# A change to a kernel

A Trainium2 kernel in raw Bass. Each change is traced through the code before it is run; then its result is given, and at the end why.

## The inputs

From the reference program:

~~~python
kernel_name = 'mk_xattn_ffn_d1_seqx_r4_8e6f6d'
~~~

The reference program's inputs, by name, type and shape:

~~~text
x: float32 [2, 1024, 256]
ctx_1024: float32 [2, 77, 256]
L0_xattn_W: float32 [256, 256]
L0_xattn_b: float32 [256]
L0_ffn_wf: float32 [256, 256]
L0_ffn_uf: float32 [256, 256]
L0_ffn_bf: float32 [256]
L0_ffn_wi: float32 [256, 256]
L0_ffn_ui: float32 [256, 256]
L0_ffn_bi: float32 [256]
L0_ffn_wc: float32 [256, 256]
L0_ffn_uc: float32 [256, 256]
L0_ffn_bc: float32 [256]
L0_ffn_wo: float32 [256, 256]
L0_ffn_uo: float32 [256, 256]
L0_ffn_bo: float32 [256]
L0_ffn_in_c: float32 [256]
~~~

## The kernel

This version passes the check below. Lines that stand in the diff are not repeated here, as marked.

~~~python
from contextlib import ExitStack
import concourse.bass as bass
from concourse import mybir
F32 = mybir.dt.float32
F32R = mybir.dt.float32r
ALU = mybir.AluOpType
ACT = mybir.ActivationFunctionType
AX = mybir.AxisListType
P = 128
STEPS, ROWS, D = 2, 1024, 256
KEYS = 77
KC = D // P
GROUPS = 2
SLAB = ROWS // GROUPS
TILES = SLAB // P
SLABS = GROUPS * STEPS
# ... lines 17 to 22 stand in the diff
    with ExitStack() as ctx:
        def sb(name, shape, dt=F32):
            return ctx.enter_context(nc.sbuf_tensor(name, shape, dt))
        def psum(name):
            return ctx.enter_context(nc.psum_tensor(name, [P, 512], F32))
        def sem(name):
            return ctx.enter_context(nc.semaphore(name))
        X = sb("X", [P, SLABS, TILES, D])
        XT = sb("XT", [P, 2, KC, SLAB])
        CW = sb("CW", [P, KC, D + STEPS * KEYS])
        W = sb("W", [P, KC, HEAD + 1, D])
# ... lines 34 to 47 stand in the diff
        T_T = sb("T_T", [P, KC, STEPS * KEYS])
        Tc_T = sb("Tc_T", [P, KC, STEPS * KEYS])
        T_rows = sb("T_rows", [KEYS, STEPS, D])
        bias0 = sb("bias0", [P, GATES * KC])
        bias1 = sb("bias1", [P, GATES * KC])
        bias_u = sb("bias_u", [P, GATES * KC])
        st1 = sb("st1", [P, SLABS, TILES, 6])
        mv1 = sb("mv1", [P, SLABS, TILES, 2])
        ve1 = sb("ve1", [P, SLABS, TILES])
        rstd1 = sb("rstd1", [P, SLABS, TILES])
        st2 = sb("st2", [P, SLABS, TILES, 6])
        mv2 = sb("mv2", [P, SLABS, TILES, 2])
        ve2 = sb("ve2", [P, SLABS, TILES])
        rstd2 = sb("rstd2", [P, SLABS, TILES])
        row_max = sb("row_max", [P, SLABS, TILES])
        exp_bias = sb("exp_bias", [P, SLABS, TILES])
        row_sum = sb("row_sum", [P, SLABS, TILES])
        row_rec = sb("row_rec", [P, SLABS, TILES])
        probs = sb("probs", [P, SLABS, TILES, KEYS])
        probs_n = sb("probs_n", [P, SLABS, TILES, KEYS])
        probs_T = sb("probs_T", [KEYS, 2, SLAB])
        H = sb("H", [P, 2, TILES, D])
        HT_hi = sb("HT_hi", [P, SLABS, KC, SLAB], F32R)
        HT_lo = sb("HT_lo", [P, SLABS, KC, SLAB], F32R)
        gate = sb("gate", [P, GATES, KC, SLAB])
        keep = sb("keep", [P, KC, SLAB])
        add = sb("add", [P, KC, SLAB])
# ... lines 75 to 86 stand in the diff
        stored = [sem(f"stored{j}") for j in range(TILES)]
# ... lines 88 to 101 stand in the diff
        s_trows = sem("s_trows")
        s_tc = sem("s_tc")
        s_trc = sem("s_trc")
        s_bps = sem("s_bps")
        s_bu = sem("s_bu")
        s_bias = sem("s_bias")
        s_st1, s_mv1, s_ve1, s_rstd1 = (sem(n) for n in ("s_st1", "s_mv1", "s_ve1", "s_rstd1"))
        s_scores = sem("s_scores")
        s_max = sem("s_max")
        s_ebias = sem("s_ebias")
        s_exp = sem("s_exp")
        s_rec = sem("s_rec")
        s_pn = sem("s_pn")
        s_pT = sem("s_pT")
        s_pTc = sem("s_pTc")
        s_att = sem("s_att")
        s_x1 = sem("s_x1")
        s_st2, s_mv2, s_ve2, s_rstd2 = (sem(n) for n in ("s_st2", "s_mv2", "s_ve2", "s_rstd2"))
        s_h = sem("s_h")
        s_hT = sem("s_hT")
        s_hhi = sem("s_hhi")
        s_hlo = sem("s_hlo")
        s_ring = sem("s_ring")
        s_act = sem("s_act")
        s_keep = sem("s_keep")
        s_add = sem("s_add")
# ... lines 128 to 136 stand in the diff
        @block.sync
        def _(sp):
            sp.dma_start(CW[:], ctx_w).then_inc(l_cw, 16)
            sp.dma_start(vec[:], vecs).then_inc(l_vec, 16)
            def load_slab(s):
                if s >= 2:
                    sp.wait_ge(s_scores, s - 1)
                sp.dma_start(XT[:, s % 2], xT[:, s]).then_inc(l_xT[s], 16)
                g, t = s // STEPS, s % STEPS
# ... lines 146 to 159 stand in the diff
                    sp.wait_ge(s_y, g * TILES + j + 1)
                    rows = out[:, g * SLAB:(g + 1) * SLAB, :].rearrange("t (p j) d -> p j t d", j=TILES)
                    sp.dma_start(rows[:, j], X[:, STEPS * g:STEPS * (g + 1), j]).then_inc(stored[j], 16)
            for j in range(TILES):
# ... lines 164 to 179 stand in the diff
                pool.wait_ge(s_ve1, s + 1)
                nc.gpsimd.tensor_tensor(rstd1[:, s], ve1[:, s], neg_half[:], ALU.pow).then_inc(s_rstd1, 1)
            def deviation2(s):
                pool.wait_ge(s_mv2, TILES * (s + 1))
# ... lines 184 to 209 stand in the diff
            nc.scalar.activation(warm[:], warm[:], ACT.Exp).then_inc(s_warm, 1)
            def exponentials(s):
                act.wait_ge(s_ebias, s + 1)
                for j in range(TILES):
                    e = nc.scalar.activation(probs[:, s, j], p_scores[:, j * KEYS:(j + 1) * KEYS], ACT.Exp,
                                             bias=exp_bias[:, s, j:j + 1], scale=rstd1[:, s, j:j + 1],
                                             accum_out=row_sum[:, s, j:j + 1])
                    e.then_inc(s_exp, 1)
            def probs_T_copy(s):
                act.wait_ge(s_pT, s + 1)
                if s >= 2:
                    act.wait_ge(s_att, 2 * (s - 1))
                nc.scalar.copy(probs_T[:, s % 2], p_probsT[0:KEYS, :]).then_inc(s_pTc, 1)
            def h_hi(s):
                for k in range(KC):
                    act.wait_ge(s_hT, KC * s + k + 1)
                    nc.scalar.copy(HT_hi[:, s, k], p_slab[k][:]).then_inc(s_hhi, 1)
            def gate_tanh(g, t, i):
                n = first["gates", g, t] + i
                oc, q = gate_of(i)
                act.wait_ge(s_ring, n + 1)
                if (t, i) == (0, 0):
                    act.wait_ge(s_bias, 4)
                if (g, t) != (0, 0):
                    act.wait_ge(s_keep, 4 * g + 2 * t + oc - 1)
                    act.wait_ge(s_add, 4 * g + 2 * t + oc - 1)
                bias = (bias0, bias1)[t]
                c = q * KC + oc
                nc.scalar.activation(gate[:, q, oc], p_ring[n % RING][:], ACT.Tanh, bias=bias[:, c:c + 1],
                                     scale=1.0 if q == 2 else 0.5).then_inc(s_act, 1)
            def c_hi(g, t, oc):
                act.wait_ge(s_c, 4 * g + 2 * t + oc + 1)
# ... lines 242 to 279 stand in the diff
            gate_tanh(0, 1, 0)
            exponentials(3)
# ... lines 282 to 291 stand in the diff
                gate_tanh(1, 0, i)
            h_hi(3)
            for i in range(3, 5):
                gate_tanh(1, 0, i)
            c_hi(1, 0, 0)
            gate_tanh(1, 0, 5)
            c_hi(1, 0, 1)
            for j in range(TILES):
                head_tanh(0, j)
            for i in range(5):
                gate_tanh(1, 1, i)
            c_hi(1, 1, 0)
            gate_tanh(1, 1, 5)
            c_hi(1, 1, 1)
            for j in range(TILES):
                head_tanh(1, j)
# ... lines 308 to 313 stand in the diff
                    nc.vector.bn_stats(st1[:, s, j], X[:, s, j]).then_inc(s_st1, 1)
                for j in range(TILES):
                    dve.wait_ge(s_st1, TILES * s + j + 1)
                    nc.vector.bn_aggr(mv1[:, s, j], st1[:, s, j]).then_inc(s_mv1, 1)
            def score_max(s):
                dve.wait_ge(s_scores, s + 1)
                nc.vector.tensor_reduce(row_max[:, s], p_scores[:, 0:TILES * KEYS].rearrange("p (j k) -> p j k", j=TILES),
                                        AX.X, ALU.max).then_inc(s_max, 1)
                dve.wait_ge(s_max, s + 1)
                dve.wait_ge(s_rstd1, s + 1)
                nc.vector.scalar_tensor_tensor(exp_bias[:, s], row_max[:, s], -1.0, rstd1[:, s], ALU.mult,
                                               ALU.mult).then_inc(s_ebias, 1)
            def normalise(s):
                dve.wait_ge(s_exp, TILES * (s + 1))
                nc.vector.reciprocal(row_rec[:, s], row_sum[:, s]).then_inc(s_rec, 1)
                dve.wait_ge(s_rec, s + 1)
                rec = row_rec[:, s].unsqueeze(2).to_broadcast([P, TILES, KEYS])
                nc.vector.tensor_tensor(probs_n[:, s], probs[:, s], rec, ALU.mult).then_inc(s_pn, 1)
            def residual(s):
# ... lines 333 to 339 stand in the diff
                    nc.vector.bn_stats(st2[:, s, j], X[:, s, j]).then_inc(s_st2, 1)
                for j in range(TILES):
                    dve.wait_ge(s_st2, TILES * s + j + 1)
                    nc.vector.bn_aggr(mv2[:, s, j], st2[:, s, j]).then_inc(s_mv2, 1)
            def layernorm(s):
                dve.wait_ge(s_rstd2, s + 1)
                if s >= 2:
                    dve.wait_ge(s_hT, KC * (s - 1))
                for j in range(TILES):
                    nc.vector.tensor_scalar(H[:, s % 2, j], X[:, s, j], mv2[:, s, j, 0:1], rstd2[:, s, j:j + 1],
                                            ALU.subtract, ALU.mult).then_inc(s_h, 1)
            def h_lo(s):
                for k in range(KC):
                    dve.wait_ge(s_hhi, KC * s + k + 1)
                    nc.vector.tensor_tensor(HT_lo[:, s, k], p_slab[k][:], HT_hi[:, s, k].bitcast(F32),
                                            ALU.subtract).then_inc(s_hlo, 1)
# ... lines 356 to 362 stand in the diff
                    nc.vector.tensor_scalar(keep[:, oc], gate[:, 0, oc], 1.0, vec[:, V_C0 + oc:V_C0 + oc + 1],
                                            ALU.add, ALU.mult).then_inc(s_keep, 1)
# ... lines 365 to 386 stand in the diff
            dve.wait_ge(l_vec, 16)
            for oc in range(KC):
                nc.vector.tensor_scalar(T_T[:, oc], p_scores[:, oc * 256:oc * 256 + STEPS * KEYS],
                                        vec[:, V_ATTN + oc:V_ATTN + oc + 1], None, ALU.add).then_inc(s_tT, 1)
            stats1(0)
            dve.wait_ge(s_tmean, 1)
            for oc in range(KC):
                nc.vector.tensor_tensor(Tc_T[:, oc], T_T[:, oc], p_probsT[:, 0:STEPS * KEYS],
                                        ALU.subtract).then_inc(s_tc, 1)
# ... lines 396 to 430 stand in the diff
            normalise(3)
            state(0, 1, 0)
            residual(3)
            c_lo(0, 1, 0)
            state(0, 1, 1)
            c_lo(0, 1, 1)
# ... lines 437 to 453 stand in the diff
            def scores(s):
                t = s % STEPS
                pe.wait_ge(l_xT[s], 16)
                pe.wait_ge(s_tc, KC)
                if s >= 1:
                    pe.wait_ge(s_exp, TILES * s)
                for j in range(TILES):
                    for k in range(KC):
                        last = mm(p_scores[:, j * KEYS:(j + 1) * KEYS], XT[:, s % 2, k, j * P:(j + 1) * P],
                                  Tc_T[:, k, t * KEYS:(t + 1) * KEYS], start=(k == 0), stop=(k == KC - 1))
                last.then_inc(s_scores, 1)
            def probs_turn(s):
                pe.wait_ge(s_pn, s + 1)
                if s >= 1:
                    pe.wait_ge(s_pTc, s)
                for j in range(TILES):
                    last = nc.tensor.transpose(p_probsT[0:KEYS, j * P:(j + 1) * P], probs_n[:, s, j], ident[:])
                last.then_inc(s_pT, 1)
            def attend(s):
# ... lines 473 to 487 stand in the diff
                                                   ident[:])
# ... lines 489 to 494 stand in the diff
                s = STEPS * g + t
# ... lines 496 to 505 stand in the diff
                                  (HT_hi, HT_lo)[b][:, s, k], start=(k == 0 and a == b),
                                  stop=(t == 0 and k == KC - 1 and a == 1))
                if t == 0:
                    last.then_inc(s_ring, 1)
            def gate_u(g, i):
                oc, q = gate_of(i)
                n = first["gates", g, 1] + i
                if g == 0 and i == 0:
                    pe.wait_ge(s_ulo, KC)
                for k in range(KC):
                    if i == 0:
                        pe.wait_ge(s_clo, 4 * g + k + 1)
                    for a, b in split3(k):
                        last = mm(p_ring[n % RING][:], (U_hi, U_lo)[a][:, k, q, oc * P:(oc + 1) * P],
                                  (C_hi, C_lo)[b][:, 0, k], start=False, stop=(k == KC - 1 and a == 1))
# ... lines 521 to 555 stand in the diff
            last.then_inc(s_tmean, 1)
            pe.wait_ge(s_ident, 1)
            for t in range(STEPS):
                for oc in range(KC):
                    last = nc.tensor.transpose(p_slab[0][0:KEYS, t * D + oc * P:t * D + (oc + 1) * P],
                                               T_T[:, oc, t * KEYS:(t + 1) * KEYS], ident[:])
# ... lines 562 to 597 stand in the diff
            gate_u(0, 2)
            gate_w(0, 1, 5)
            probs_turn(3)
            gate_u(0, 3)
            attend(3)
            gate_u(0, 4)
            gate_u(0, 5)
            for i in range(3):
                gate_w(1, 0, i)
            h_turn(3)
            for i in range(3, 6):
                gate_w(1, 0, i)
            for g in range(GROUPS):
                if g == 1:
                    for i in range(4):
                        gate_w(1, 1, i)
                    gate_u(1, 0)
                    gate_u(1, 1)
                    gate_w(1, 1, 4)
                    gate_u(1, 2)
# ... lines 618 to 631 stand in the diff
    from concourse.bass_utils import run_bass_kernel_spmd
    def rows(name):
        return np.asarray(inputs[name])
    def chunks(a):
        return a.reshape(KC, P, -1).transpose(1, 0, 2)
    x = rows("x")
    xT = x.reshape(STEPS, GROUPS, P, TILES, KC, P).transpose(5, 1, 0, 4, 3, 2).reshape(P, SLABS, KC, SLAB)
    ctx_w = np.concatenate([chunks(rows("L0_xattn_W").T), chunks(rows("ctx_1024").reshape(-1, D).T)], axis=2)
    wT = np.stack([chunks(rows("L0_ffn_" + n).T) for n in ("wf", "wi", "wc", "wo")], axis=2)
    uT = np.stack([chunks(rows("L0_ffn_" + n).T) for n in ("uf", "ui", "uc", "uo")], axis=2)
    vecs = np.concatenate([rows(n).reshape(KC, P).T for n in
                           ("L0_ffn_bf", "L0_ffn_bi", "L0_ffn_bc", "L0_xattn_b", "L0_ffn_in_c")], axis=1)
    arrays = {"x": x, "xT": xT, "ctx_w": ctx_w, "wT": wT, "uT": uT, "vecs": vecs,
              "bo": rows("L0_ffn_bo").reshape(1, D)}
    arrays = {n: np.ascontiguousarray(a) for n, a in arrays.items()}
    nc = bacc.Bacc("TRN2", target_bir_lowering=False, num_devices=1)
    aps = {n: nc.dram_tensor(n, a.shape, F32, kind="ExternalInput").ap() for n, a in arrays.items()}
    out = nc.dram_tensor("out", x.shape, F32, kind="ExternalOutput").ap()
    build(nc, out=out, **aps)
    r = run_bass_kernel_spmd(nc, [arrays], core_ids=[0])
    return r.results[0]["out"]
~~~

## The check

Each version is built for the chip and then run in the instruction-level simulator with its race detector on. The run must end, and the outputs must be finite and agree with the reference within bounds. A version can fail by a data race, a semaphore race, a deadlock, NaN or inf, wrong values, a read of memory that it has not written, or a refusal by the build. The simulator fills memory that was never written with NaN and refuses most reads of bytes that still belong to an earlier tile. The race detector takes semaphore waits and drains, with what follows from them, as order. Queue order serves between TensorE's matmuls and transposes, except in the row-tile case below; on another engine it does not order a compute instruction's write after an earlier compute instruction's read, whatever the distance. It also counts as data races, when nothing orders them, two engines on one PSUM bank and 32-partition quadrant, reads included; two matmuls from different row tiles of one tiling mode into one bank and quadrant; and two Pool instructions in which different Q7 cores both read or both write the same 16 partitions, the cores being counted from each operand's start partition. A wait on an engine's compute instruction covers its earlier compute instructions. Most reads of SBUF or PSUM bytes last written under another tensor's name are refused, padding included.

## Change 1, to the kernel above

~~~diff
--- before.py
+++ after.py
@@ -17,6 +17,7 @@
 EPS = 1e-5
 GATES = 3
 HEAD = 3
+WARM = 9
 RING = 4
 V_GATE, V_ATTN, V_C0, V_COUNT = 0, GATES * KC, GATES * KC + KC, GATES * KC + 2 * KC
 def build(nc, x, xT, ctx_w, wT, uT, vecs, bo, out):
@@ -34,14 +35,10 @@
         U = sb("U", [P, KC, HEAD + 1, D])
         W_hi = sb("W_hi", [P, KC, HEAD + 1, D], F32R)
         W_lo = sb("W_lo", [P, KC, HEAD + 1, D], F32R)
-        U_half = sb("U_half", [P, KC, HEAD + 1, D])
         U_hi = sb("U_hi", [P, KC, HEAD + 1, D], F32R)
         U_lo = sb("U_lo", [P, KC, HEAD + 1, D], F32R)
         vec = sb("vec", [P, V_COUNT])
-        bo_rows = sb("bo_rows", [33, STEPS * D])
-        bo_hilo = sb("bo_hilo", [33, STEPS * D], F32R)
-        ones_f = sb("ones_f", [33, P])
-        ones_r = sb("ones_r", [33, P], F32R)
+        bo_all = sb("bo_all", [P, D])
         ident = sb("ident", [P, P])
         mean_w = sb("mean_w", [P, P])
         neg_half = sb("neg_half", [P, TILES])
@@ -75,12 +72,16 @@
         C = sb("C", [P, 2, KC, SLAB])
         C_hi = sb("C_hi", [P, 2, KC, SLAB], F32R)
         C_lo = sb("C_lo", [P, 2, KC, SLAB], F32R)
+        head_c = sb("head_c", [P, TILES, D])
         head = sb("head", [P, TILES, STEPS, D])
         warm = sb("warm", [P, 1])
         p_scores = psum("p_scores")
         p_probsT = psum("p_probsT")
         p_slab = [psum(f"p_slab{k}") for k in range(2)]
         p_ring = [psum(f"p_ring{k}") for k in range(RING)]
+        p_head_c = [p_scores, p_probsT, *p_slab]
+        def p_att(s):
+            return p_ring[2:4] if s == 1 else p_slab
         l_cw, l_vec, l_bo, l_w, l_u = (sem(n) for n in ("l_cw", "l_vec", "l_bo", "l_w", "l_u"))
         l_x = [sem(f"l_x{s}") for s in range(SLABS)]
         l_xT = [sem(f"l_xT{s}") for s in range(SLABS)]
@@ -88,14 +89,12 @@
         s_warm = sem("s_warm")
         s_zero = sem("s_zero")
         s_ident = sem("s_ident")
-        s_ones = sem("s_ones")
+        s_half = sem("s_half")
+        s_mean = sem("s_mean")
         s_whi = sem("s_whi")
         s_wlo = sem("s_wlo")
-        s_uhalf = sem("s_uhalf")
         s_uhi = sem("s_uhi")
         s_ulo = sem("s_ulo")
-        s_bohi = sem("s_bohi")
-        s_bolo = sem("s_bolo")
         s_tps = sem("s_tps")
         s_tT = sem("s_tT")
         s_tmean = sem("s_tmean")
@@ -128,9 +127,15 @@
         s_c = sem("s_c")
         s_chi = sem("s_chi")
         s_clo = sem("s_clo")
+        s_hc = sem("s_hc")
+        s_hcb = sem("s_hcb")
+        s_pre = sem("s_pre")
+        s_tanh = sem("s_tanh")
         s_y = sem("s_y")
         first = {("gates", 0, 0): 0, ("gates", 0, 1): 6, ("gates", 1, 0): 12, ("head", 0): 18,
                  ("gates", 1, 1): 22, ("head", 1): 28}
+        def taken(n):
+            return n + 1 - TILES * sum(first["head", g] < n for g in range(GROUPS))
         def gate_of(i):
             return i // GATES, i % GATES
         block = ctx.enter_context(nc.Block())
@@ -146,14 +151,11 @@
                 rows = x[t, g * SLAB:(g + 1) * SLAB, :].rearrange("(p j) d -> p j d", j=TILES)
                 sp.dma_start(X[:, s], rows).then_inc(l_x[s], 16)
             load_slab(0)
+            load_slab(1)
             sp.dma_start(W[:], wT).then_inc(l_w, 16)
-            load_slab(1)
             sp.dma_start(U[:], uT).then_inc(l_u, 16)
-            sp.wait_ge(s_zero, 1)
-            for t in range(STEPS):
-                for p in (0, 32):
-                    sp.dma_start(bo_rows[p:p + 1, t * D:(t + 1) * D], bo).then_inc(l_bo, 16)
             load_slab(2)
+            sp.dma_start(bo_all[:], bo.to_broadcast([P, D])).then_inc(l_bo, 16)
             load_slab(3)
             for g in range(GROUPS):
                 for j in range(TILES):
@@ -164,16 +166,12 @@
                 sp.wait_ge(stored[j], 16 * GROUPS)
         @block.gpsimd
         def _(pool):
-            nc.gpsimd.memset(bo_rows[:], 0.0).then_inc(s_zero, 1)
-            nc.gpsimd.memset(mean_w[:], 1.0 / D).then_inc(s_ones, 1)
             nc.gpsimd.memset(ident[:], 0.0).then_inc(s_zero, 1)
-            pool.wait_ge(s_zero, 2)
+            pool.wait_ge(s_zero, 1)
             nc.gpsimd.affine_select(out=ident[:], in_=ident[:], compare_op=ALU.not_equal, fill=1.0, base=0,
                                     pattern=[[-1, P]], channel_multiplier=1).then_inc(s_ident, 1)
-            nc.gpsimd.memset(neg_half[:], -0.5).then_inc(s_ones, 1)
-            nc.gpsimd.memset(ones_f[:], 1.0).then_inc(s_ones, 1)
-            pool.wait_ge(s_ones, 3)
-            nc.gpsimd.tensor_copy(ones_r[:], ones_f[:]).then_inc(s_ones, 1)
+            nc.gpsimd.memset(neg_half[:], -0.5).then_inc(s_half, 1)
+            pool.wait_ge(s_half, 1)
             def deviation1(s):
                 pool.wait_ge(s_mv1, TILES * (s + 1))
                 nc.gpsimd.tensor_scalar(ve1[:, s], mv1[:, s, :, 1], EPS, 1.0, ALU.add, ALU.mult).then_inc(s_ve1, 1)
@@ -184,26 +182,24 @@
                 nc.gpsimd.tensor_scalar(ve2[:, s], mv2[:, s, :, 1], EPS, 1.0, ALU.add, ALU.mult).then_inc(s_ve2, 1)
                 pool.wait_ge(s_ve2, s + 1)
                 nc.gpsimd.tensor_tensor(rstd2[:, s], ve2[:, s], neg_half[:], ALU.pow).then_inc(s_rstd2, 1)
-            deviation1(0)
-            deviation1(1)
-            for k in range(KC):
+            def w_lo(k):
                 pool.wait_ge(s_whi, k + 1)
                 nc.gpsimd.tensor_tensor(W_lo[:, k], W[:, k], W_hi[:, k].bitcast(F32), ALU.subtract).then_inc(s_wlo, 1)
+            def u_lo(k):
+                pool.wait_ge(s_uhi, k + 1)
+                nc.gpsimd.tensor_tensor(U_lo[:, k], U[:, k], U_hi[:, k].bitcast(F32), ALU.subtract).then_inc(s_ulo, 1)
+            deviation1(0)
+            w_lo(0)
+            deviation1(1)
+            w_lo(1)
             deviation2(0)
-            pool.wait_ge(l_u, 16)
-            for k in range(KC):
-                nc.gpsimd.tensor_scalar(U_half[:, k], U[:, k], 0.5, 1.0, ALU.mult, ALU.mult).then_inc(s_uhalf, 1)
-            for k in range(KC):
-                pool.wait_ge(s_uhi, k + 1)
-                pool.wait_ge(s_uhalf, k + 1)
-                nc.gpsimd.tensor_tensor(U_lo[:, k], U_half[:, k], U_hi[:, k].bitcast(F32),
-                                        ALU.subtract).then_inc(s_ulo, 1)
-                if k == 0:
-                    deviation2(1)
-            for s in range(2, SLABS):
-                deviation1(s)
-            for s in range(2, SLABS):
-                deviation2(s)
+            deviation1(2)
+            u_lo(0)
+            deviation2(1)
+            u_lo(1)
+            deviation1(3)
+            deviation2(2)
+            deviation2(3)
         @block.scalar
         def _(act):
             act.wait_ge(s_warm, 1)
@@ -242,38 +238,36 @@
                 if g == 1 and t == 0:
                     act.wait_ge(s_ring, 12)
                 if g == 1 and t == 1:
-                    act.wait_ge(s_ring, 22)
-                nc.scalar.copy(C_hi[:, t, oc], C[:, t, oc]).then_inc(s_chi, 1)
+                    act.wait_ge(s_hc, TILES)
+                nc.scalar.mul(C_hi[:, t, oc], C[:, t, oc], 0.5).then_inc(s_chi, 1)
             def head_tanh(g, j):
-                n = first["head", g] + j
-                act.wait_ge(s_ring, n + 1)
-                if g == 1:
-                    act.wait_ge(s_y, j + 1)
-                nc.scalar.activation(head[:, j].rearrange("p t d -> p (t d)"), p_ring[n % RING][:],
-                                     ACT.Tanh).then_inc(s_act, 1)
+                act.wait_ge(s_pre, TILES * g + j + 1)
+                nc.scalar.activation(head[:, j], head[:, j], ACT.Tanh).then_inc(s_tanh, 1)
+            def w_hi(k):
+                act.wait_ge(l_w, 16)
+                nc.scalar.copy(W_hi[:, k], W[:, k]).then_inc(s_whi, 1)
+            def u_hi(k):
+                act.wait_ge(l_u, 16)
+                nc.scalar.copy(U_hi[:, k], U[:, k]).then_inc(s_uhi, 1)
             act.wait_ge(s_trows, 1)
             nc.scalar.copy(T_rows[:], p_slab[0][0:KEYS, :].rearrange("p (t d) -> p t d", t=STEPS)).then_inc(s_trc, 1)
             exponentials(0)
-            act.wait_ge(l_w, 16)
-            nc.scalar.copy(W_hi[:, 0], W[:, 0]).then_inc(s_whi, 1)
+            w_hi(0)
             probs_T_copy(0)
-            nc.scalar.copy(W_hi[:, 1], W[:, 1]).then_inc(s_whi, 1)
+            w_hi(1)
             exponentials(1)
+            u_hi(0)
             probs_T_copy(1)
-            act.wait_ge(l_u, 16)
-            nc.scalar.mul(U_hi[:, 0], U[:, 0], 0.5).then_inc(s_uhi, 1)
+            u_hi(1)
             h_hi(0)
-            nc.scalar.mul(U_hi[:, 1], U[:, 1], 0.5).then_inc(s_uhi, 1)
-            act.wait_ge(l_bo, 16 * 4)
-            nc.scalar.copy(bo_hilo[:], bo_rows[:]).then_inc(s_bohi, 1)
             gate_tanh(0, 0, 0)
+            exponentials(2)
             gate_tanh(0, 0, 1)
-            exponentials(2)
+            h_hi(1)
             gate_tanh(0, 0, 2)
             gate_tanh(0, 0, 3)
-            h_hi(1)
+            probs_T_copy(2)
             c_hi(0, 0, 0)
-            probs_T_copy(2)
             gate_tanh(0, 0, 4)
             gate_tanh(0, 0, 5)
             c_hi(0, 0, 1)
@@ -282,10 +276,10 @@
             gate_tanh(0, 1, 1)
             h_hi(2)
             gate_tanh(0, 1, 2)
+            gate_tanh(0, 1, 3)
             probs_T_copy(3)
-            gate_tanh(0, 1, 3)
+            c_hi(0, 1, 0)
             gate_tanh(0, 1, 4)
-            c_hi(0, 1, 0)
             gate_tanh(0, 1, 5)
             c_hi(0, 1, 1)
             for i in range(3):
@@ -308,6 +302,7 @@
         @block.vector
         def _(dve):
             nc.vector.memset(warm[:], 0.0).then_inc(s_warm, 1)
+            nc.vector.memset(mean_w[:], 1.0 / D).then_inc(s_mean, 1)
             def stats1(s):
                 dve.wait_ge(l_x[s], 16)
                 for j in range(TILES):
@@ -333,7 +328,7 @@
                 for i in range(2):
                     dve.wait_ge(s_att, 2 * s + i + 1)
                     nc.vector.scalar_tensor_tensor(X[:, s, 2 * i:2 * i + 2],
-                                                   p_slab[i][:].rearrange("p (j d) -> p j d", j=2), 0.0,
+                                                   p_att(s)[i][:].rearrange("p (j d) -> p j d", j=2), 0.0,
                                                    X[:, s, 2 * i:2 * i + 2], ALU.max, ALU.add).then_inc(s_x1, 1)
                 for j in range(TILES):
                     dve.wait_ge(s_x1, 2 * s + j // 2 + 1)
@@ -356,7 +351,7 @@
             def state(g, t, oc):
                 n = first["gates", g, t] + GATES * oc
                 done = 4 * g + 2 * t + oc
-                dve.wait_ge(s_act, n + 1)
+                dve.wait_ge(s_act, taken(n))
                 if done >= 2:
                     dve.wait_ge(s_c, done - 1)
                 if t == 0:
@@ -365,22 +360,37 @@
                 else:
                     nc.vector.scalar_tensor_tensor(keep[:, oc], gate[:, 0, oc], 1.0, C[:, 0, oc],
                                                    ALU.add, ALU.mult).then_inc(s_keep, 1)
-                dve.wait_ge(s_act, n + GATES)
+                dve.wait_ge(s_act, taken(n + GATES - 1))
                 nc.vector.scalar_tensor_tensor(add[:, oc], gate[:, 1, oc], 1.0, gate[:, 2, oc],
                                                ALU.add, ALU.mult).then_inc(s_add, 1)
                 dve.wait_ge(s_keep, done + 1)
                 dve.wait_ge(s_add, done + 1)
                 if g == 1:
                     dve.wait_ge(s_clo, 2 * t + oc + 1)
-                    dve.wait_ge(s_chi, 2 * t + oc + 1)
                 nc.vector.scalar_tensor_tensor(C[:, t, oc], keep[:, oc], (1.0, 0.5)[t], add[:, oc],
                                                ALU.mult, ALU.add).then_inc(s_c, 1)
             def c_lo(g, t, oc):
                 dve.wait_ge(s_chi, 4 * g + 2 * t + oc + 1)
-                nc.vector.tensor_tensor(C_lo[:, t, oc], C[:, t, oc], C_hi[:, t, oc].bitcast(F32),
-                                        ALU.subtract).then_inc(s_clo, 1)
+                nc.vector.scalar_tensor_tensor(C_lo[:, t, oc], C[:, t, oc], 0.5, C_hi[:, t, oc].bitcast(F32),
+                                               ALU.mult, ALU.subtract).then_inc(s_clo, 1)
+            def head_bias(g, j):
+                if (g, j) == (0, 0):
+                    dve.wait_ge(l_bo, 16)
+                dve.wait_ge(s_hc, TILES * g + j + 1)
+                if g == 1:
+                    dve.wait_ge(s_pre, j + 1)
+                nc.vector.tensor_tensor(head_c[:, j], p_head_c[j][:, 0:D], bo_all[:], ALU.add).then_inc(s_hcb, 1)
+            def head_sum(g, j):
+                n = first["head", g] + j
+                dve.wait_ge(s_ring, n + 1)
+                dve.wait_ge(s_hcb, TILES * g + j + 1)
+                if g == 1:
+                    dve.wait_ge(s_y, j + 1)
+                c = head_c[:, j].unsqueeze(1).to_broadcast([P, STEPS, D])
+                nc.vector.tensor_tensor(head[:, j], p_ring[n % RING][:].rearrange("p (t d) -> p t d", t=STEPS), c,
+                                        ALU.add).then_inc(s_pre, 1)
             def output(g, j):
-                dve.wait_ge(s_act, first["head", g] + j + 1)
+                dve.wait_ge(s_tanh, TILES * g + j + 1)
                 x1 = X[:, STEPS * g:STEPS * (g + 1), j]
                 nc.vector.tensor_tensor(x1, head[:, j], x1, ALU.add).then_inc(s_y, 1)
             dve.wait_ge(s_tps, 1)
@@ -396,35 +406,31 @@
             score_max(0)
             stats1(1)
             normalise(0)
+            residual(0)
             score_max(1)
-            residual(0)
+            stats1(2)
+            layernorm(0)
             normalise(1)
-            layernorm(0)
             n = 2 * KC
-            dve.wait_ge(s_bps, 1)
-            nc.vector.tensor_tensor(bias_u[:], p_ring[3][:, 0:GATES * KC], vec[:, 0:GATES * KC], ALU.add).then_inc(s_bu, 1)
             nc.vector.tensor_scalar(bias1[:, 0:n], vec[:, 0:n], 0.5, None, ALU.mult).then_inc(s_bias, 1)
             nc.vector.tensor_copy(bias1[:, n:], vec[:, n:n + KC]).then_inc(s_bias, 1)
+            dve.wait_ge(s_bps, 1)
+            nc.vector.tensor_tensor(bias_u[:], p_ring[1][:, 0:GATES * KC], vec[:, 0:GATES * KC], ALU.add).then_inc(s_bu, 1)
             dve.wait_ge(s_bu, 1)
             nc.vector.tensor_scalar(bias0[:, 0:n], bias_u[:, 0:n], 0.5, None, ALU.mult).then_inc(s_bias, 1)
             nc.vector.tensor_copy(bias0[:, n:], bias_u[:, n:]).then_inc(s_bias, 1)
             h_lo(0)
             residual(1)
-            score_max_ready = 2
-            stats1(2)
+            score_max(2)
             layernorm(1)
-            score_max(score_max_ready)
+            normalise(2)
+            stats1(3)
+            h_lo(1)
             state(0, 0, 0)
-            normalise(2)
-            h_lo(1)
+            c_lo(0, 0, 0)
+            residual(2)
             state(0, 0, 1)
-            c_lo(0, 0, 0)
             c_lo(0, 0, 1)
-            dve.wait_ge(s_bohi, 1)
-            nc.vector.tensor_tensor(bo_hilo[32:33, :], bo_rows[32:33, :], bo_hilo[32:33, :].bitcast(F32),
-                                    ALU.subtract).then_inc(s_bolo, 1)
-            residual(2)
-            stats1(3)
             layernorm(2)
             score_max(3)
             h_lo(2)
@@ -437,17 +443,21 @@
             layernorm(3)
             state(1, 0, 0)
             h_lo(3)
+            c_lo(1, 0, 0)
             state(1, 0, 1)
-            c_lo(1, 0, 0)
             c_lo(1, 0, 1)
-            for j in range(TILES):
-                output(0, j)
-            state(1, 1, 0)
-            c_lo(1, 1, 0)
-            state(1, 1, 1)
-            c_lo(1, 1, 1)
-            for j in range(TILES):
-                output(1, j)
+            for g in range(GROUPS):
+                if g == 1:
+                    for oc in range(KC):
+                        state(1, 1, oc)
+                        c_lo(1, 1, oc)
+                head_bias(g, 0)
+                head_sum(g, 0)
+                for j in range(1, TILES):
+                    head_bias(g, j)
+                    head_sum(g, j)
+                    output(g, j - 1)
+                output(g, TILES - 1)
         @block.tensor
         def _(pe):
             mm = nc.tensor.matmul
@@ -473,15 +483,17 @@
                 pe.wait_ge(s_pTc, s + 1)
                 if s == 0:
                     pe.wait_ge(s_trc, 1)
-                if s >= 1:
+                if s >= 2:
                     pe.wait_ge(s_hlo, KC * s)
                 for j in range(TILES):
-                    a = mm(p_slab[j // 2][:, (j % 2) * D:(j % 2 + 1) * D], probs_T[:, s % 2, j * P:(j + 1) * P],
+                    a = mm(p_att(s)[j // 2][:, (j % 2) * D:(j % 2 + 1) * D], probs_T[:, s % 2, j * P:(j + 1) * P],
                            T_rows[:, s % STEPS], start=True, stop=True)
                     if j % 2:
                         a.then_inc(s_att, 1)
             def h_turn(s):
                 pe.wait_ge(s_h, TILES * (s + 1))
+                if s == 1:
+                    pe.wait_ge(s_hlo, KC)
                 for k in range(KC):
                     for j in range(TILES):
                         last = nc.tensor.transpose(p_slab[k][:, j * P:(j + 1) * P], H[:, s % 2, j, k * P:(k + 1) * P],
@@ -489,6 +501,13 @@
                     last.then_inc(s_hT, 1)
             def split3(k):
                 return ((0, 0), (0, 1), (1, 0))
+            def wait_bank(n):
+                for g in range(GROUPS):
+                    if 0 <= n - RING - first["head", g] < TILES:
+                        pe.wait_ge(s_pre, TILES * g + n - RING - first["head", g] + 1)
+                        return
+                if n >= RING:
+                    pe.wait_ge(s_act, taken(n - RING))
             def gate_w(g, t, i):
                 oc, q = gate_of(i)
                 n = first["gates", g, t] + i
@@ -496,10 +515,11 @@
                 pe.wait_ge(s_hlo, KC * (s + 1))
                 if n == 0:
                     pe.wait_ge(s_wlo, KC)
-                if n == 3:
-                    pe.wait_ge(s_bias, 4)
-                if n >= RING:
-                    pe.wait_ge(s_act, n - RING + 1)
+                if n == 1:
+                    pe.wait_ge(s_bu, 1)
+                if n in (2, 3):
+                    pe.wait_ge(s_x1, 4)
+                wait_bank(n)
                 for k in range(KC):
                     for a, b in split3(k):
                         last = mm(p_ring[n % RING][:], (W_hi, W_lo)[a][:, k, q, oc * P:(oc + 1) * P],
@@ -521,35 +541,47 @@
                 last.then_inc(s_ring, 1)
             def head_w(g, j):
                 n = first["head", g] + j
-                if g == 0 and j == 0:
-                    pe.wait_ge(s_bolo, 1)
-                    pe.wait_ge(s_ones, 4)
-                pe.wait_ge(s_act, n - RING + 1)
-                mm(p_ring[n % RING][:], ones_r[:], bo_hilo[:], start=True, stop=False, skip_group_check=True)
+                wait_bank(n)
                 for t in range(STEPS):
                     for k in range(KC):
                         for a, b in split3(k):
-                            mm(p_ring[n % RING][:, t * D:(t + 1) * D],
-                               (HT_hi, HT_lo)[a][:, STEPS * g + t, k, j * P:(j + 1) * P],
-                               (W_hi, W_lo)[b][:, k, HEAD], start=False, stop=False, skip_group_check=True)
-            def head_c(g, j):
-                n = first["head", g] + j
+                            last = mm(p_ring[n % RING][:, t * D:(t + 1) * D],
+                                      (HT_hi, HT_lo)[a][:, STEPS * g + t, k, j * P:(j + 1) * P],
+                                      (W_hi, W_lo)[b][:, k, HEAD], start=(k == 0 and a == b),
+                                      stop=(k == KC - 1 and a == 1))
+                last.then_inc(s_ring, 1)
+            def head_c_part(g, j):
+                if g == 0:
+                    pe.wait_ge(*((s_exp, TILES * SLABS), (s_pTc, SLABS), (s_hlo, KC * SLABS), (s_hlo, KC * SLABS))[j])
+                else:
+                    pe.wait_ge(s_hcb, j + 1)
                 for k in range(KC):
                     if j == 0:
                         pe.wait_ge(s_clo, 4 * g + 2 + k + 1)
                     for a, b in split3(k):
-                        u = (U_hi, U_lo)[b][:, k, HEAD].unsqueeze(1).to_broadcast([P, STEPS, D])
-                        last = mm(p_ring[n % RING][:].rearrange("p (t d) -> p t d", t=STEPS),
-                                  (C_hi, C_lo)[a][:, 1, k, j * P:(j + 1) * P], u, start=False,
-                                  stop=(k == KC - 1 and a == 1), skip_group_check=True)
-                last.then_inc(s_ring, 1)
+                        last = mm(p_head_c[j][:, 0:D], (C_hi, C_lo)[a][:, 1, k, j * P:(j + 1) * P],
+                                  (U_hi, U_lo)[b][:, k, HEAD], start=(k == 0 and a == b),
+                                  stop=(k == KC - 1 and a == 1))
+                last.then_inc(s_hc, 1)
+            def u_c0():
+                pe.wait_ge(l_u, 16)
+                pe.wait_ge(l_vec, 16)
+                for q in range(GATES):
+                    for oc in range(KC):
+                        c = q * KC + oc
+                        for k in range(KC):
+                            last = mm(p_ring[1][:, c:c + 1], U[:, k, q, oc * P:(oc + 1) * P],
+                                      vec[:, V_C0 + k:V_C0 + k + 1], start=(k == 0), stop=(k == KC - 1))
+                last.then_inc(s_bps, 1)
+            pe.wait_ge(s_mean, 1)
+            for _ in range(WARM):
+                mm(p_ring[0][:, 0:P], mean_w[:], mean_w[:], start=True, stop=True)
             pe.wait_ge(l_cw, 16)
             for oc in range(KC):
                 for k in range(KC):
                     last = mm(p_scores[:, oc * 256:oc * 256 + STEPS * KEYS], CW[:, k, oc * P:(oc + 1) * P],
                               CW[:, k, D:D + STEPS * KEYS], start=(k == 0), stop=(k == KC - 1))
             last.then_inc(s_tps, 1)
-            pe.wait_ge(s_ones, 1)
             pe.wait_ge(s_tT, KC)
             for oc in range(KC):
                 last = mm(p_probsT[:, 0:STEPS * KEYS], mean_w[:], T_T[:, oc], start=(oc == 0), stop=(oc == KC - 1))
@@ -562,36 +594,26 @@
             last.then_inc(s_trows, 1)
             scores(0)
             probs_turn(0)
+            attend(0)
             scores(1)
-            attend(0)
-            pe.wait_ge(l_u, 16)
-            pe.wait_ge(l_vec, 16)
-            for q in range(GATES):
-                for oc in range(KC):
-                    c = q * KC + oc
-                    for k in range(KC):
-                        last = mm(p_ring[3][:, c:c + 1], U[:, k, q, oc * P:(oc + 1) * P],
-                                  vec[:, V_C0 + k:V_C0 + k + 1], start=(k == 0), stop=(k == KC - 1))
-            last.then_inc(s_bps, 1)
+            u_c0()
             probs_turn(1)
+            attend(1)
+            scores(2)
             h_turn(0)
             gate_w(0, 0, 0)
-            attend(1)
             gate_w(0, 0, 1)
-            scores(2)
+            h_turn(1)
             gate_w(0, 0, 2)
             gate_w(0, 0, 3)
-            h_turn(1)
+            probs_turn(2)
             gate_w(0, 0, 4)
-            probs_turn(2)
+            attend(2)
             gate_w(0, 0, 5)
-            for i in range(2):
+            for i in range(4):
                 gate_w(0, 1, i)
-            attend(2)
-            for i in range(2, 4):
-                gate_w(0, 1, i)
+            scores(3)
             gate_u(0, 0)
-            scores(3)
             gate_u(0, 1)
             gate_w(0, 1, 4)
             h_turn(2)
@@ -618,14 +640,10 @@
                     gate_w(1, 1, 5)
                     for i in range(3, 6):
                         gate_u(1, i)
-                head_w(g, 0)
-                head_w(g, 1)
-                head_c(g, 0)
-                head_w(g, 2)
-                head_c(g, 1)
-                head_w(g, 3)
-                head_c(g, 2)
-                head_c(g, 3)
+                for j in range(TILES):
+                    head_w(g, j)
+                for j in range(TILES):
+                    head_c_part(g, j)
 def kernel(**inputs):
     import numpy as np
     import concourse.bacc as bacc
~~~

### Trace

1. Hunks in order.
 - WARM=9 is added.
 - SBUF: U_half, bo_rows, bo_hilo, ones_f and ones_r go. bo_all [P,256] and head_c [P,4,256] come.
 - PSUM: p_head_c aliases p_scores, p_probsT and the two slabs. p_att(1) is p_ring[2:4].
 - Semaphores: s_half, s_mean, s_hc, s_hcb, s_pre and s_tanh come. s_ones, s_uhalf, s_bohi and s_bolo go. taken(n) maps a ring index to an s_act count.
 - SP: slab 1 loads before W; one broadcast DMA fills bo_all.
 - Pool: fewer constants, w_lo and u_lo interleaved with the deviations.
 - ACT: U_hi is a plain copy, C_hi is 0.5*C, the head tanh works in place in SBUF, and the order changes.
 - DVE: mean_w memset, p_att reads, s_chi wait dropped in state, c_lo scaled, head_bias and head_sum added, order changed.
 - PE: warm-up matmuls, wait_bank, u_c0 in p_ring[1], split head matmuls, order changed.

2. Space and names. U_half alone was 2*4*256*4 = 8192 bytes. The additions are 1024 + 4096, so the total shrinks. The PE function head_c is now head_c_part, so it does not hide the tensor. The printed uses of s_ones all disappear.

3. Arithmetic. At t=0, keep=(1+tf)*c0 and add=(1+ti)*g, so C is twice the cell. At t=1, 0.5*(1+tf)*C + add is again twice the cell. Formerly half of U multiplied C. Now C_hi rounds 0.5*C, C_lo is `0.5*C - C_hi`, and U_hi+U_lo is the full U, so the product is equal. The u_c0 product always used full U with c0. The head bias is added once, in head_bias, and head_sum spreads it over both steps.

4. Constants. mean_w is written by DVE; PE waits `s_mean, 1` before the warm-up. The nine warm matmuls write p_ring[0] columns 0:128, which nobody reads; gate_w(0,0,0) overwrites them with start, in TensorE order. Pool's ident memset reaches s_zero 1 before affine_select, and PE waits s_ident. neg_half is closed by s_half 1. bo_all receives one DMA of 16, and head_bias(0,0) waits 16. U_lo reads U after s_uhi, whose ACT producer waited l_u, so the dropped Pool wait is carried over.

5. Does attend(1) in p_ring[2:4] collide? Nothing used banks 2 and 3 before. residual(1) reads bank i after s_att 3 or 4, and each increment follows the second half of its own bank. gate_w n=2 and n=3 wait `s_x1, 4`, which is both reads of residual(1). Bank 1 holds u_c0; DVE reads it after s_bps, and n=1 waits s_bu 1. Bank 0 needs nothing. bias0 and bias1 reach ACT through s_bias 4.

6. The slabs. attend(0) writes them and residual(0) reads them. h_turn(0) waits s_h 4, from layernorm(0), issued after residual(0), and a wait covers earlier DVE work. h_turn(1) no longer has an attend(1) before it on the slab, so its readers are h_hi(0) and h_lo(0): `s_hlo, KC` covers h_lo(0), and h_lo waited s_hhi. attend(2) waits s_hlo 4, attend(3) waits 6. h_turn(2) and h_turn(3) wait s_h 12 and 16, behind residual(2) and residual(3).

7. The counts of s_act. Gates give 18 tanh before head 0, then 6. taken(0)=1, taken(17)=18, taken(22)=23-4=19, taken(27)=24. wait_bank(18) waits 15, wait_bank(21) waits 18. wait_bank(22): 22-4-18=0, so s_pre 1; wait_bank(25) gives s_pre 4. wait_bank(26) is s_act 19, the tanh of n=22. wait_bank(28) is taken(24)=21, wait_bank(31) is 24. No head n is passed to taken. s_ring still gets one increment per n in order: head_w supplies 19 to 22, and gate_u(1,0) makes 23, as gate_tanh(1,1,0) expects.

8. Is the dropped s_chi wait in state a race? ACT reads C in c_hi(0,t,oc). state(1,t,oc) waits `s_clo, 2*t+oc+1`, and that c_lo waited for the same s_chi. The order follows through it. C_hi[:,0] is rewritten after s_ring 12, when all gate_u(0) are complete. C_hi[:,1] is rewritten after `s_hc, TILES`, all four head_c_part(0). C_lo follows s_chi.

9. The head banks. p_scores in head_c_part(0,0) follows s_exp 16; exponentials(3) waited s_ebias, hence score_max(3). p_probsT follows s_pTc 4. The slabs follow s_hlo 8, which also puts residual(3) and h_hi(3) behind. For g=1, `s_hcb, j+1` covers the DVE read of the same bank. The DVE ops have one PSUM input each. head_w starts at t=0 and again at t=1 in one bank: the second start clears bits after the first group is complete, and its data stays. The last pair of k=1 is (1,0), so stop is given.

10. The head buffers. head_c[:,j] is rewritten after s_pre j+1, head_sum(0,j) complete. head[:,j] is rewritten after s_y j+1; that output waited s_tanh, so ACT is finished too. head_tanh(1,j) waits s_pre 5+j and output(1,j) waits s_tanh 5+j. The ring bank of n=18+j is freed by s_pre, as step 7 counted.

11. Deadlock, early part. SP blocks only at slab 2 (s_scores 1) and slab 3 (s_scores 2). W and U lie before both. ACT w_hi(0) follows exponentials(0); Pool w_lo(0) then lets deviation1(1) run, and score_max(1) follows. residual(0) needs attend(0), which needs probs_T_copy(0), after w_hi(0): free. stats1(2) needs slab 2 only. layernorm(0) needs w_lo(1), hence w_hi(1), after probs_T_copy(0): free. normalise(1) precedes the s_bps wait, and u_c0 precedes probs_turn(1): free. h_turn(0), h_lo(0) and gate_w(0,0,0) follow.

12. Middle part. ACT exponentials(2) needs score_max(2), after residual(1); PE issues attend(1) and scores(2) before h_turn(0), so it runs. layernorm(1) needs deviation2(1) behind u_lo(0), whose u_hi(0) is early. h_hi(1) needs h_turn(1), with gate_w(0,0,1) before it. state(0,0,0) needs tanh 3, fed by n=2. c_hi(0,0,0) follows probs_T_copy(2), whose probs_turn(2) needs normalise(2), earlier on DVE. gate_w(0,1,3) needs s_act 6. gate_u(0,0) needs s_clo 2, after state(0,0,1); before that residual(2) needs attend(2), already issued.

13. Late part. ACT now has gate_tanh(0,1,3) ahead of probs_T_copy(3). It needs s_ring 10 from gate_u(0,3), which PE issues before attend(3) and after probs_turn(3). probs_turn(3) needs exponentials(3), fed by scores(3) earlier: no cycle. residual(3) precedes c_lo(0,1,0), and attend(3) needs only s_pTc 4 and s_hlo 6. h_hi(3) sits after three (1,0) tanh; n=14 needs s_act 11. DVE c_lo(1,0,0) needs c_hi(1,0,0), placed before gate_tanh(1,0,5). PE issues all head_c_part(0) before waiting s_pre. state(1,1,0) needs tanh 19 and 21; head_tanh(0,3) ahead of them needs s_pre 4, already given.

14. Same-engine hazards on DVE: keep and add are guarded by `s_c, done - 1`. stats1(s) reads X before residual(s) and its reads are waited through s_st1. output rewrites X long after s_h was consumed by PE, in the chain to s_tanh.

15. Weighing. No fault was found. The riskiest new access is attend(1) into p_ring[2:4], closed by `pe.wait_ge(s_x1, 4)`; next is the head reuse of p_scores, closed by s_exp 16. What remains is the chance of a refusal of the broadcast DRAM source, whose step-0 source the Trainium skill permits. The forecast is a pass.

Verdict before the run: it passes the check (chance of passing: 88 in 100).

### Result

The version passed the check.

## Why change 1 passed

A near version deadlocked:

~~~text
DeadlockException: Deadlock detected!
simulate(): machine quiescent with 30 timeline(s) still parked — deadlock:
  core 0 I-1245: parked on SemWait { wait: SyncWait { sync_type: semaphore, id: 158, ant_name: Some("s_act"), wait_mode: sem_ge_imm, wait_value: Some(24), wait_reg: None }, receive_overhead_ns: 29 }
  core 0 I-1301: parked on SemWait { wait: SyncWait { sync_type: semaphore, id: 96, ant_name: Some("barrier_Pool_Activation_PE_DVE_SP_gather"), wait_mode: sem_ge_imm, wait_value: Some(4), wait_reg: None }, receive_overhead_ns: 8 }
[cut]
~~~

From that version to this one:

~~~diff
--- before.py
+++ after.py
@@ -135,4 +135,6 @@
         first = {("gates", 0, 0): 0, ("gates", 0, 1): 6, ("gates", 1, 0): 12, ("head", 0): 18,
                  ("gates", 1, 1): 22, ("head", 1): 28}
+        def taken(n):
+            return n + 1 - TILES * sum(first["head", g] < n for g in range(GROUPS))
         def gate_of(i):
             return i // GATES, i % GATES
@@ -350,5 +352,5 @@
                 n = first["gates", g, t] + GATES * oc
                 done = 4 * g + 2 * t + oc
-                dve.wait_ge(s_act, n + 1)
+                dve.wait_ge(s_act, taken(n))
                 if done >= 2:
                     dve.wait_ge(s_c, done - 1)
@@ -359,5 +361,5 @@
                     nc.vector.scalar_tensor_tensor(keep[:, oc], gate[:, 0, oc], 1.0, C[:, 0, oc],
                                                    ALU.add, ALU.mult).then_inc(s_keep, 1)
-                dve.wait_ge(s_act, n + GATES)
+                dve.wait_ge(s_act, taken(n + GATES - 1))
                 nc.vector.scalar_tensor_tensor(add[:, oc], gate[:, 1, oc], 1.0, gate[:, 2, oc],
                                                ALU.add, ALU.mult).then_inc(s_add, 1)
@@ -501,10 +503,10 @@
                 return ((0, 0), (0, 1), (1, 0))
             def wait_bank(n):
-                m = n - RING
-                before = [first["head", g] for g in range(GROUPS) if first["head", g] <= m]
-                if before and m < before[-1] + TILES:
-                    pe.wait_ge(s_pre, TILES * (len(before) - 1) + m - before[-1] + 1)
-                elif m >= 0:
-                    pe.wait_ge(s_act, m + 1 - TILES * len(before))
+                for g in range(GROUPS):
+                    if 0 <= n - RING - first["head", g] < TILES:
+                        pe.wait_ge(s_pre, TILES * g + n - RING - first["head", g] + 1)
+                        return
+                if n >= RING:
+                    pe.wait_ge(s_act, taken(n - RING))
             def gate_w(g, t, i):
                 oc, q = gate_of(i)
~~~

The easiest place to break was the count of `s_act`. In this version `head_tanh` increments `s_tanh`, so only the 24 gate tanhs increment `s_act`, while `first` still numbers the heads 18 to 21 and the last gates 22 to 27. `taken(n)` subtracts the four heads before a gate: `state(1, 1, 0)` waits for 19 and 21, `state(1, 1, 1)` for 22 and 24, all reachable.

The near version waited for `n + 1` and `n + GATES`. For `state(1, 1, 0)` these are 23 and 25. ACT reaches 23 after `for i in range(5): gate_tanh(1, 1, i)`, then `c_hi(1, 1, 0)` waits for `s_c` 7, which `state(1, 1, 0)` must give. DVE waits for 25, above the total of 24. `gate_tanh(1, 1, 5)`, the 24th increment, is never reached. The message shows I-1245 parked on `s_act` 24. That is likely the PE wait of `wait_bank(31)`, a victim of the stall; the DVE wait is not in the printed part.

The `wait_bank` rewrite gives the same values for every index used: `s_pre` 1 to 4 for 22 to 25, then `s_act` 19 to 24. The repair is in the two `state` waits. The rule comes from the code: a wait above all increments cannot end.

The trace in hindsight. The forecast was right. Steps 7 and 13 decided it: 24 increments in all, `taken(22)=19`, `taken(24)=21`, `taken(27)=24`, and 19 and 21 for `state(1, 1, 0)`; all recount correctly. Step 11 is false as written in "SP blocks only at slab 2 (s_scores 1) and slab 3 (s_scores 2)": that holds for the loads, but SP later also waits on `s_y` and `stored[j]`. The early order it argues is unaffected. Step 15 ranked `attend(1)` in `p_ring[2:4]` as riskiest; the near run points to the `s_act` count instead, which step 7 had closed. The pass settles in the simulator the doubt about the broadcast source of `bo_all`. A chip run is not run.

To carry over. When some instructions move from a shared counting semaphore to a new one, recount every remaining wait on the old one, on each engine, against its new total and against the increments possible before that wait.
